# Phase A: per-group layer-norm statistics pipelined into the tanh, transpose and projection loop, with value evacuation moved to ScalarE

A Trainium2 kernel in raw Bass, reviewed for correctness before it was run.

## The reference

~~~python
import numpy as np
import jax
import jax.numpy as jnp
def _softmax(x, axis=-1):
    return jax.nn.softmax(x, axis=axis)
def _gelu(x):
    return jax.nn.gelu(x, approximate=True)
def _silu(x):
    return jax.nn.silu(x)
def _sigmoid(x):
    return jax.nn.sigmoid(x)
def _layernorm(x, axis=-1, eps=1e-05):
    m = jnp.mean(x, axis=axis, keepdims=True)
    v = jnp.var(x, axis=axis, keepdims=True)
    return (x - m) / jnp.sqrt(v + eps)
def _scatter_add(tgt, idx, src, axis=0):
    return tgt.at[idx].add(src)
def _segment_sum(src, seg, n):
    return jax.ops.segment_sum(src, seg, n)
kernel_name = 'mk_seq_preln_d2_jaxref_r4_398adb'
def setup_inputs(seed: int=0):
    np.random.seed(seed)
    _w = jnp.asarray
    def _L0_attn_setup():
        import jax, jax.numpy as jnp
        import numpy as np
        B, L, D, H = (4, 1024, 256, 16)
        LN_EPS = 1e-05
        def _gated_delta_rule(q, k, v, lam, beta, d):
            def step(S, inp):
                k_t, v_t, q_t = inp
                S = lam * S
                u = beta * (v_t - jnp.einsum('kv,k->v', S, k_t))
                S = S + k_t[:, None] * u[None, :]
                o = jnp.einsum('kv,k->v', S, q_t)
                return (S, o)
            def scan_one(k_h, v_h, q_h):
                S0 = jnp.zeros((d, d), dtype=q.dtype)
                _, o = jax.lax.scan(step, S0, (k_h, v_h, q_h))
                return o
            return jax.vmap(scan_one)(k, v, q)
        key = jax.random.key(seed)
        k0, k1 = jax.random.split(key, 2)
        x = jax.random.normal(k0, (B, L, D), dtype=jnp.float32)
        W = jax.random.normal(k1, (D, D), dtype=jnp.float32) / jnp.sqrt(D).astype(jnp.float32)
        ln_gamma = jnp.ones((D,), dtype=jnp.float32)
        ln_beta = jnp.zeros((D,), dtype=jnp.float32)
        eta = jnp.asarray(0.01, dtype=jnp.float32)
        lam_logit = jnp.asarray(np.log(0.99) - np.log(0.01), dtype=jnp.float32)
        return {'x': x, 'W': W, 'ln_gamma': ln_gamma, 'ln_beta': ln_beta, 'eta': eta, 'lam_logit': lam_logit}
    _L0_attn_in = _L0_attn_setup()
    def _L0_ffn_setup():
        import jax, jax.numpy as jnp
        import numpy as np
        H = 256
        I = 128
        E = 8
        TOPK = 2
        NGROUP = 4
        TOPKG = 2
        SCALE = 1.0
        B, S = (4, 256)
        def _gate(xf, gate_weight, bias):
            T = xf.shape[0]
            logits = xf @ gate_weight.T
            scores = jax.nn.sigmoid(logits)
            scores_for_choice = scores + bias[None, :]
            gsz = E // NGROUP
            grp = scores_for_choice.reshape(T, NGROUP, gsz)
            group_scores = jax.lax.top_k(grp, 2)[0].sum(-1)
            _, group_idx = jax.lax.top_k(group_scores, TOPKG)
            rows = jnp.arange(T)[:, None]
            group_mask = jnp.zeros((T, NGROUP), xf.dtype).at[rows, group_idx].set(1.0)
            score_mask = jnp.broadcast_to(group_mask[:, :, None], (T, NGROUP, gsz)).reshape(T, E)
            tmp_scores = jnp.where(score_mask > 0, scores_for_choice, 0.0)
            _, topk_idx = jax.lax.top_k(tmp_scores, TOPK)
            topk_weight = jnp.take_along_axis(scores, topk_idx, axis=1)
            if TOPK > 1:
                topk_weight = topk_weight / (topk_weight.sum(-1, keepdims=True) + 1e-20)
            topk_weight = topk_weight * SCALE
            return (topk_idx, topk_weight)
        key = jax.random.key(seed)
        k0, k1, k2, k3, k4 = jax.random.split(key, 5)
        return {'hidden_states': jax.random.normal(k0, (B, S, H), jnp.float32), 'gate_weight': jax.random.normal(k1, (E, H), jnp.float32) * (1.0 / np.sqrt(H)), 'e_score_correction_bias': jnp.zeros((E,), jnp.float32), 'gate_proj': jax.random.normal(k2, (E, I, H), jnp.float32) * 0.02, 'up_proj': jax.random.normal(k3, (E, I, H), jnp.float32) * 0.02, 'down_proj': jax.random.normal(k4, (E, H, I), jnp.float32) * 0.02}
    _L0_ffn_in = _L0_ffn_setup()
    def _L1_attn_setup():
        import jax, jax.numpy as jnp
        import numpy as np
        B, T, E, H = (2, 512, 256, 16)
        D = E // H
        key = jax.random.key(seed)
        k = jax.random.split(key, 6)
        return {'x': jax.random.normal(k[0], (B, T, E), dtype=jnp.float32), 'w_att_val': jax.random.normal(k[1], (H, D, D), dtype=jnp.float32) * (6.0 / D) ** 0.5, 'wv_w': jax.random.normal(k[2], (E, E), dtype=jnp.float32) * E ** (-0.5), 'wv_b': jnp.zeros((E,), dtype=jnp.float32), 'out_w': jax.random.normal(k[3], (E, E), dtype=jnp.float32) * E ** (-0.5), 'out_b': jnp.zeros((E,), dtype=jnp.float32)}
    _L1_attn_in = _L1_attn_setup()
    def _L1_ffn_setup():
        import jax, jax.numpy as jnp
        import numpy as np
        DIM = 256
        HIDDEN = 768
        SCALE = 1.0 / 127.0
        def _dequant(w_int, dtype):
            return w_int.astype(dtype) * jnp.asarray(SCALE, dtype)
        key = jax.random.key(seed)
        k_x, k_g, k_u, k_d = jax.random.split(key, 4)
        x = jax.random.normal(k_x, (4, 512, DIM), dtype=jnp.float32)
        w_gate = jax.random.randint(k_g, (HIDDEN, DIM), -127, 128, dtype=jnp.int32)
        w_up = jax.random.randint(k_u, (HIDDEN, DIM), -127, 128, dtype=jnp.int32)
        w_down = jax.random.randint(k_d, (DIM, HIDDEN), -127, 128, dtype=jnp.int32)
        return {'x': x, 'w_gate': w_gate, 'w_up': w_up, 'w_down': w_down}
    _L1_ffn_in = _L1_ffn_setup()
    _d = {'L0_attn_x': _L0_attn_in['x'], 'L0_attn_W': _L0_attn_in['W'], 'L0_attn_ln_gamma': _L0_attn_in['ln_gamma'], 'L0_attn_ln_beta': _L0_attn_in['ln_beta'], 'L0_attn_eta': _L0_attn_in['eta'], 'L0_attn_lam_logit': _L0_attn_in['lam_logit'], 'L0_ffn_gate_weight': _L0_ffn_in['gate_weight'], 'L0_ffn_e_score_correction_bias': _L0_ffn_in['e_score_correction_bias'], 'L0_ffn_gate_proj': _L0_ffn_in['gate_proj'], 'L0_ffn_up_proj': _L0_ffn_in['up_proj'], 'L0_ffn_down_proj': _L0_ffn_in['down_proj'], 'L1_attn_w_att_val': _L1_attn_in['w_att_val'], 'L1_attn_wv_w': _L1_attn_in['wv_w'], 'L1_attn_wv_b': _L1_attn_in['wv_b'], 'L1_attn_out_w': _L1_attn_in['out_w'], 'L1_attn_out_b': _L1_attn_in['out_b'], 'L1_ffn_w_gate': _L1_ffn_in['w_gate'], 'L1_ffn_w_up': _L1_ffn_in['w_up'], 'L1_ffn_w_down': _L1_ffn_in['w_down']}
    _x0 = _d['L0_attn_x']
    _d['L0_attn_x'] = jax.random.normal(jax.random.fold_in(jax.random.key(seed), 1), (2, 2048, 256), dtype=_x0.dtype)
    del _x0
    return _d
def reference(L0_attn_x, L0_attn_W, L0_attn_ln_gamma, L0_attn_ln_beta, L0_attn_eta, L0_attn_lam_logit, L0_ffn_gate_weight, L0_ffn_e_score_correction_bias, L0_ffn_gate_proj, L0_ffn_up_proj, L0_ffn_down_proj, L1_attn_w_att_val, L1_attn_wv_w, L1_attn_wv_b, L1_attn_out_w, L1_attn_out_b, L1_ffn_w_gate, L1_ffn_w_up, L1_ffn_w_down):
    def _L0_attn_ref(x, W, ln_gamma, ln_beta, eta, lam_logit):
        import jax, jax.numpy as jnp
        import numpy as np
        B, L, D, H = (4, 1024, 256, 16)
        LN_EPS = 1e-05
        def _gated_delta_rule(q, k, v, lam, beta, d):
            def step(S, inp):
                k_t, v_t, q_t = inp
                S = lam * S
                u = beta * (v_t - jnp.einsum('kv,k->v', S, k_t))
                S = S + k_t[:, None] * u[None, :]
                o = jnp.einsum('kv,k->v', S, q_t)
                return (S, o)
            def scan_one(k_h, v_h, q_h):
                S0 = jnp.zeros((d, d), dtype=q.dtype)
                _, o = jax.lax.scan(step, S0, (k_h, v_h, q_h))
                return o
            return jax.vmap(scan_one)(k, v, q)
        Bx, Lx, Dx = x.shape
        d = Dx // H
        lam = jax.nn.sigmoid(lam_logit)
        beta = eta * (1.0 - lam) / d
        x_act = jnp.tanh(x)
        static_out = jnp.einsum('bld,ed->ble', x_act, W)
        def to_heads(t):
            return t.reshape(Bx, Lx, H, d).transpose(0, 2, 1, 3).reshape(Bx * H, Lx, d)
        q = to_heads(x_act)
        k = q
        v = to_heads(static_out)
        o = _gated_delta_rule(q, k, v, lam, beta, d)
        o_dyn = o.reshape(Bx, H, Lx, d).transpose(0, 2, 1, 3).reshape(Bx, Lx, Dx)
        y = static_out + o_dyn
        mu = jnp.mean(y, axis=-1, keepdims=True)
        var = jnp.mean(jnp.square(y - mu), axis=-1, keepdims=True)
        return (y - mu) * jax.lax.rsqrt(var + LN_EPS) * ln_gamma + ln_beta
    def _L0_ffn_ref(hidden_states, gate_weight, e_score_correction_bias, gate_proj, up_proj, down_proj):
        import jax, jax.numpy as jnp
        import numpy as np
        H = 256
        I = 128
        E = 8
        TOPK = 2
        NGROUP = 4
        TOPKG = 2
        SCALE = 1.0
        B, S = (4, 256)
        def _gate(xf, gate_weight, bias):
            T = xf.shape[0]
            logits = xf @ gate_weight.T
            scores = jax.nn.sigmoid(logits)
            scores_for_choice = scores + bias[None, :]
            gsz = E // NGROUP
            grp = scores_for_choice.reshape(T, NGROUP, gsz)
            group_scores = jax.lax.top_k(grp, 2)[0].sum(-1)
            _, group_idx = jax.lax.top_k(group_scores, TOPKG)
            rows = jnp.arange(T)[:, None]
            group_mask = jnp.zeros((T, NGROUP), xf.dtype).at[rows, group_idx].set(1.0)
            score_mask = jnp.broadcast_to(group_mask[:, :, None], (T, NGROUP, gsz)).reshape(T, E)
            tmp_scores = jnp.where(score_mask > 0, scores_for_choice, 0.0)
            _, topk_idx = jax.lax.top_k(tmp_scores, TOPK)
            topk_weight = jnp.take_along_axis(scores, topk_idx, axis=1)
            if TOPK > 1:
                topk_weight = topk_weight / (topk_weight.sum(-1, keepdims=True) + 1e-20)
            topk_weight = topk_weight * SCALE
            return (topk_idx, topk_weight)
        Bv, Sv, Hv = hidden_states.shape
        xf = hidden_states.reshape(-1, Hv).astype(jnp.float32)
        topk_idx, topk_weight = _gate(xf, gate_weight.astype(jnp.float32), e_score_correction_bias.astype(jnp.float32))
        y = jnp.zeros_like(xf)
        for e in range(E):
            combine_w = jnp.where(topk_idx == e, topk_weight, 0.0).sum(-1)
            g = xf @ gate_proj[e].T
            u = xf @ up_proj[e].T
            o = jax.nn.silu(g) * u @ down_proj[e].T
            y = y + combine_w[:, None] * o
        return y.reshape(Bv, Sv, Hv)
    def _L1_attn_ref(x, w_att_val, wv_w, wv_b, out_w, out_b):
        import jax, jax.numpy as jnp
        import numpy as np
        B, T, E, H = (2, 512, 256, 16)
        D = E // H
        b, t, e = x.shape
        h, d, _ = w_att_val.shape
        x_h = x.reshape(b, t, h, d).transpose(0, 2, 1, 3)
        xw = jnp.einsum('bhtd,hde->bhte', x_h, w_att_val)
        att = jnp.einsum('bhte,bhse->bhts', xw, x_h) / jnp.sqrt(jnp.asarray(d, x.dtype))
        att = jax.nn.softmax(att, axis=-1)
        vx = x @ wv_w.T + wv_b
        vx = vx.reshape(b, t, h, d).transpose(0, 2, 1, 3)
        o = jnp.einsum('bhts,bhsd->bhtd', att, vx)
        o = o.transpose(0, 2, 1, 3).reshape(b, t, e)
        return o @ out_w.T + out_b
    def _L1_ffn_ref(x, w_gate, w_up, w_down):
        import jax, jax.numpy as jnp
        import numpy as np
        DIM = 256
        HIDDEN = 768
        SCALE = 1.0 / 127.0
        def _dequant(w_int, dtype):
            return w_int.astype(dtype) * jnp.asarray(SCALE, dtype)
        wg = _dequant(w_gate, x.dtype)
        wu = _dequant(w_up, x.dtype)
        wd = _dequant(w_down, x.dtype)
        gate = jnp.einsum('bsd,hd->bsh', x, wg)
        up = jnp.einsum('bsd,hd->bsh', x, wu)
        h = jax.nn.silu(gate) * up
        return jnp.einsum('bsh,dh->bsd', h, wd)
    x = L0_attn_x
    x = x + _L0_attn_ref(_layernorm(x, axis=-1), L0_attn_W, L0_attn_ln_gamma, L0_attn_ln_beta, L0_attn_eta, L0_attn_lam_logit)
    x = x + _L0_ffn_ref(_layernorm(x, axis=-1), L0_ffn_gate_weight, L0_ffn_e_score_correction_bias, L0_ffn_gate_proj, L0_ffn_up_proj, L0_ffn_down_proj)
    x = x + _L1_attn_ref(_layernorm(x, axis=-1), L1_attn_w_att_val, L1_attn_wv_w, L1_attn_wv_b, L1_attn_out_w, L1_attn_out_b)
    x = x + _L1_ffn_ref(_layernorm(x, axis=-1), L1_ffn_w_gate, L1_ffn_w_up, L1_ffn_w_down)
    return x
_drawn_inputs = setup_inputs
def setup_inputs(seed=0):
    import zlib
    import numpy as np
    out = dict(_drawn_inputs(seed))
    spreads = {'L0_attn_ln_gamma': (1.0, 0.2),
     'L0_attn_ln_beta': (0.0, 0.1),
     'L0_ffn_e_score_correction_bias': (0.0, 0.8),
     'L1_attn_wv_b': (0.0, 0.1),
     'L1_attn_out_b': (0.0, 0.1)}
    factors = {'L0_ffn_gate_weight': 7.122,
     'L0_ffn_gate_proj': 6.071,
     'L0_ffn_up_proj': 5.973,
     'L0_ffn_down_proj': 6.006}
    for name, (base, spread) in spreads.items():
        noise = np.random.default_rng([zlib.crc32(name.encode()), seed]).standard_normal(out[name].shape)
        drawn = base * np.exp(spread * noise) if base else spread * noise
        out[name] = jnp.asarray(drawn.astype(out[name].dtype))
    for name, factor in factors.items():
        out[name] = (out[name] * factor).astype(out[name].dtype)
    return out
~~~

## The kernel before

This version passed the check below.

Parts that the change does not touch are left out, as marked.

~~~python
import numpy as np
import concourse.bass as bass
from concourse import mybir
from contextlib import ExitStack
P = 128
ALU = mybir.AluOpType
ACT = mybir.ActivationFunctionType
AX = mybir.AxisListType
F32 = mybir.dt.float32
BF16 = mybir.dt.bfloat16
I32 = mybir.dt.int32
F32R = mybir.dt.float32r
B, L, D, H = 2, 2048, 256, 16
d = D // H
BL = B * L
NT = BL // P
TPB = L // P
KC = D // P
GT = 4
NG = NT // GT
GTOK = GT * P
EPS = 1e-5
C = 8
VG = 4
VW = d // VG
NQ = L // (P // (B * H))
QB = NQ // C
SEG = 256
NSEG = L // SEG
QT = SEG // 4
QBLK = QT // C
SR = SEG // 4
NE, I_E = 8, 128
NGRP = 4
HID = 768
HC = HID // P
FSCALE = 1.0 / 127.0
MAGIC = float(0x5F3759DF)
class Chain:
    def __init__(self, eng, sem):
        self.eng, self.sem, self.n = eng, sem, 0
    def link(self, ins):
        self.n += 1
        ins.then_inc(self.sem, 1)
        self.eng.wait_ge(self.sem, self.n)
    def clear(self):
        self.eng.sem_clear(self.sem)
        self.n = 0
def rstd(dve, ch, mv, ve, ti, tj, t, rs, nm):
    ch.link(dve.tensor_scalar(ve, mv[:, :, 1], EPS, None, ALU.add))
    ch.link(dve.tensor_scalar(ti, ve.bitcast(I32), 1, None, ALU.arith_shift_right))
    ch.link(dve.tensor_scalar(tj, ti, -1.0, MAGIC, ALU.mult, ALU.add))
    r = tj.bitcast(F32)
    for step in range(3):
        ch.link(dve.tensor_tensor(t, r, r, ALU.mult))
        ch.link(dve.scalar_tensor_tensor(t, t, -0.5, ve, ALU.mult, ALU.mult))
        ch.link(dve.scalar_tensor_tensor(rs, t, 1.5, r, ALU.add, ALU.mult))
        r = rs
    return dve.scalar_tensor_tensor(nm, mv[:, :, 0], -1.0, rs, ALU.mult, ALU.mult)
def phase_a(nc, T, x_in, wT_in, kh, vh):
    X, ident = T["X"], T["ident"]
    with ExitStack() as c:
        sb = lambda n, s, dt=F32: c.enter_context(nc.sbuf_tensor("a_" + n, s, dt))
        sem = lambda n: c.enter_context(nc.semaphore("a_" + n))
        wT = sb("wT", [P, KC, D])
        st = sb("st", [P, NT, 6]); mv = sb("mv", [P, NT, 2])
        ve = sb("ve", [P, NT]); ti = sb("ti", [P, NT], I32); tj = sb("tj", [P, NT], I32); tt = sb("tt", [P, NT])
        rs = sb("rs", [P, NT]); nm = sb("nm", [P, NT])
        xa = sb("xa", [P, 2, GT, D]); xaT = sb("xaT", [P, 2, KC, GTOK]); vs = sb("vs", [P, 2, GT, D])
        psT = c.enter_context(nc.psum_tensor("a_psT", [P, 2, KC, GTOK], F32))
        psV = c.enter_context(nc.psum_tensor("a_psV", [P, 2, GT, D], F32))
        x_loaded = [sem(f"x_loaded{g}") for g in range(NG)]
        w_loaded = sem("w_loaded")
        chain = sem("chain"); stats = sem("stats")
        tanh_done = sem("tanh_done"); turned = sem("turned"); turned_kept = sem("turned_kept")
        v_done = sem("v_done"); v_kept = sem("v_kept")
        k_stored = [sem(f"k_stored{i}") for i in range(2)]
        v_stored = [sem(f"v_stored{i}") for i in range(2)]
        block = c.enter_context(nc.Block())
        @block.sync
        def _(sp):
            xt = x_in.rearrange("(n p) c -> p n c", p=P)
            sp.dma_start(X[:, 0:GT], xt[:, 0:GT]).then_inc(x_loaded[0], 16)
            sp.dma_start(wT[:], wT_in.rearrange("(k p) n -> p k n", p=P)).then_inc(w_loaded, 16)
            sp.dma_start(ident[:], T["ident_in"]).then_inc(w_loaded, 16)
            for g in range(1, NG):
                sp.dma_start(X[:, GT * g:GT * (g + 1)], xt[:, GT * g:GT * (g + 1)]).then_inc(x_loaded[g], 16)
            with sp.Fori(0, NG // 2) as i:
                for par in range(2):
                    g = 2 * i + par
                    sp.wait_ge(tanh_done, g * GT + GT)
                    for j in range(GT):
                        t0 = g * GTOK + j * P
                        sp.dma_start(kh[:, bass.ds(t0, P), :].rearrange("h t e -> t h e"),
                                     xa[:, par, j].rearrange("p (h e) -> p h e", h=H)).then_inc(k_stored[par], 16)
                    sp.wait_ge(v_kept, g + 1)
                    for j in range(GT):
                        t0 = g * GTOK + j * P
                        sp.dma_start(vh[:, bass.ds(t0, P), :].rearrange("h t e -> t h e"),
                                     vs[:, par, j].rearrange("p (h e) -> p h e", h=H)).then_inc(v_stored[par], 16)
            for par in range(2):
                sp.wait_ge(k_stored[par], NG // 2 * GT * 16 + GT * 16)
                sp.wait_ge(v_stored[par], NG // 2 * GT * 16 + GT * 16)
        @block.vector
        def _(dve):
            for par in range(2):
                dve.sem_inc(v_stored[par], GT * 16)
            ch = Chain(dve, chain)
            for g in range(NG):
                dve.wait_ge(x_loaded[g], 16)
                for n in range(GT * g, GT * g + GT):
                    last = nc.vector.bn_stats(st[:, n], X[:, n])
                ch.link(last)
                for n in range(GT * g, GT * g + GT):
                    last = nc.vector.bn_aggr(mv[:, n], st[:, n])
            ch.link(last)
            rstd(nc.vector, ch, mv[:], ve[:], ti[:], tj[:], tt[:], rs[:], nm[:]).then_inc(stats, 1)
            with dve.Fori(0, NG // 2) as i:
                for par in range(2):
                    g = 2 * i + par
                    dve.wait_ge(turned, g + 1)
                    nc.vector.tensor_copy(xaT[:, par], psT[:, par]).then_inc(turned_kept, 1)
                    dve.wait_ge(v_done, g + 1)
                    dve.wait_ge(v_stored[par], i * (GT * 16) + GT * 16)
                    nc.vector.tensor_copy(vs[:, par], psV[:, par]).then_inc(v_kept, 1)
        @block.scalar
        def _(act):
            for par in range(2):
                act.sem_inc(k_stored[par], GT * 16)
            act.wait_ge(stats, 1)
            with act.Fori(0, NG // 2) as i:
                for par in range(2):
                    g = 2 * i + par
                    act.wait_ge(k_stored[par], i * (GT * 16) + GT * 16)
                    act.wait_ge(turned_kept, g + 1)
                    for j in range(GT):
                        n = g * GT + j
                        nc.scalar.activation(xa[:, par, j], X[:, bass.ds(n, 1), :].rearrange("p a c -> p (a c)"), ACT.Tanh,
                                             bias=nm[:, bass.ds(n, 1)], scale=rs[:, bass.ds(n, 1)]).then_inc(tanh_done, 1)
        @block.tensor
        def _(pe):
            pe.sem_inc(turned_kept, 2)
            pe.wait_ge(w_loaded, 32)
            with pe.Fori(0, NG // 2) as i:
                for par in range(2):
                    g = 2 * i + par
                    pe.wait_ge(tanh_done, g * GT + GT)
                    pe.wait_ge(turned_kept, g + 1)
                    for k in range(KC):
                        for j in range(GT):
                            last = nc.tensor.transpose(psT[:, par, k, j * P:(j + 1) * P],
                                                       xa[:, par, j, k * P:(k + 1) * P], ident[:])
                    last.then_inc(turned, 1)
                    pe.wait_ge(turned_kept, g + 3)
                    for j in range(GT):
                        for k in range(KC):
                            last = nc.tensor.matmul(psV[:, par, j], xaT[:, par, k, j * P:(j + 1) * P], wT[:, k],
                                                    start=(k == 0), stop=(k == KC - 1))
                    last.then_inc(v_done, 1)
def head_quarters(ap, b):
    return ap[:, b * L:(b + 1) * L].rearrange("h (q t) e -> h q (t e)", q=L // NQ)
def phase_b(nc, T, eta_in, logit_in, kh, vh, kd, kt, tm, vg, w1):
    lam_c = T["lam_c"]
    with ExitStack() as c:
        sb = lambda n, s, dt=F32: c.enter_context(nc.sbuf_tensor("b_" + n, s, dt))
        sem = lambda n: c.enter_context(nc.semaphore("b_" + n))
        HB = QB // 2
        HQ = NQ // 2
        SQ = NQ // 8
        OWN = (2, 4)
        rows = [i for i in range(1, C) if i not in OWN]
        Kq = sb("Kq", [P, NQ, d]); Vq = sb("Vq", [P, NQ, d]); S1 = sb("S1", [P, NQ * d])
        prod = sb("prod", [P, 2, HB * (C - 1) * d]); own = sb("own", [P, HB * max(OWN) * d])
        sq = sb("sq", [P, 2, SQ, d])
        N = sb("N", [P, QB, C, C]); Tm = sb("Tm", [P, QB, C, C])
        ksq = sb("ksq", [P, NQ])
        s_in = sb("s_in", [P, 2]); s_t = sb("s_t", [P, 4])
        pw = sb("pw", [P, C]); pwK = sb("pwK", [P, C]); cN = sb("cN", [P, C, C])
        scal_loaded = sem("scal_loaded"); k_loaded = [sem(f"k_loaded{hf}") for hf in range(2)]; v_loaded = sem("v_loaded")
        chain = sem("chain"); pchain = sem("pchain")
        expz = sem("expz"); zeroed = sem("zeroed"); powers = sem("powers")
        prod_ready = sem("prod_ready"); prod_used = sem("prod_used"); sq_ready = sem("sq_ready"); sq_used = sem("sq_used")
        vg_ready = sem("vg_ready"); vg_stored = sem("vg_stored")
        kd_ready = sem("kd_ready"); kt_ready = sem("kt_ready"); tm_ready = sem("tm_ready"); w1_ready = sem("w1_ready")
# ... lines 185 to 225 left out
        def _(act):
            a = nc.scalar
            act.wait_ge(scal_loaded, 32)
            a.activation(s_t[:, 0:1], s_in[:, 0:1], ACT.Exp, scale=-1.0).then_inc(expz, 1)
            act.wait_ge(v_loaded, 32)
            a.activation(S1[:].rearrange("p (g t w) -> p g t w", g=VG, w=VW),
                         Vq[:].rearrange("p t (g w) -> p g t w", g=VG), ACT.Copy).then_inc(vg_ready, 1)
            act.wait_ge(k_loaded[1], 32)
            act.wait_ge(powers, 1)
            act.wait_ge(vg_ready, 1)
            for i in range(C):
                last = a.activation(Vq[:].rearrange("p (n i) e -> p n i e", i=C)[:, :, i], Kb[:, :, i], ACT.Copy, scale=pw[:, i:i + 1])
            last.then_inc(kd_ready, 1)
            for i in range(NQ // SQ):
# ... lines 240 to 243 left out
            for i in range(C):
                last = a.activation(S1[:].rearrange("p (n i e) -> p n i e", i=C, e=d)[:, :, i], Kb[:, :, i], ACT.Copy, scale=pwK[:, i:i + 1])
            last.then_inc(kt_ready, 1)
        @block.gpsimd
        def _(pool):
# ... lines 249 to 255 left out
            for hf in range(2):
                pool.wait_ge(k_loaded[hf], 32)
                for i in rows:
# ... lines 259 to 261 left out
                    m += 1
        @block.vector
        def _(dve):
            v = nc.vector
            ch = Chain(dve, chain)
            dve.wait_ge(expz, 1)
# ... lines 268 to 286 left out
            for hf in range(2):
# ... lines 288 to 300 left out
                for i in range(1, C):
                    t = own[:, 0:HB * i * i].rearrange("p (n j k) -> p n j k", n=HB, j=i)
                    ch.link(v.tensor_tensor(t, N[:, nb, i:i + 1, 0:i].to_broadcast([P, HB, i, i]),
                                            Tm[:, nb, 0:i, 0:i].rearrange("p n k j -> p n j k"), ALU.mult))
                    ins = v.tensor_reduce(Tm[:, nb, i, 0:i], t, AX.X, ALU.add, negate=True)
                    if i < C - 1:
                        ch.link(ins)
# ... lines 308 to 312 left out
def phase_c(nc, T, W, kd, kt, tm, vg, vh, w1, ug, yd, xp, qp, vx):
    X, ident, lam_c = T["X"], T["ident"], T["lam_c"]
    with ExitStack() as c:
        sb = lambda n, s, dt=F32: c.enter_context(nc.sbuf_tensor("c_" + n, s, dt))
        ps = lambda n, s: c.enter_context(nc.psum_tensor("c_" + n, s, F32))
        sem = lambda n: c.enter_context(nc.semaphore("c_" + n))
# ... lines 319 to 325 left out
        Y = sb("Y", [P, GT, D]); xn = sb("xn", [P, GT, D]); xnT = sb("xnT", [P, KC, GTOK])
        st = sb("st", [P, GT, 6]); mv = sb("mv", [P, GT, 2])
        ve = sb("ve", [P, GT]); ti = sb("ti", [P, GT], I32); tj = sb("tj", [P, GT], I32); tt = sb("tt", [P, GT])
        rs = [sb(f"rs{i}", [P, GT]) for i in range(3)]; nm = [sb(f"nm{i}", [P, GT]) for i in range(3)]
        gw = sb("gw", [P, KC, NE]); wg = sb("wg", [P, KC, NE, I_E]); wu = sb("wu", [P, KC, NE, I_E]); wd = sb("wd", [P, NE, D])
        ez = sb("ez", [P, GT, NE]); e1 = sb("e1", [P, GT, NE]); sco = sb("sco", [P, GT, NE]); sfc = sb("sfc", [P, GT, NE])
# ... lines 332 to 337 left out
        vst = sb("vst", [P, H, GT, 32])
        psT = ps("psT", [P, KC, GTOK]); psGU = ps("psGU", [P, 2, GTOK]); psB = ps("psB", [P, 2, GTOK]); psY = ps("psY", [P, GT, D])
        seg_loaded = [sem(f"seg_loaded{q}") for q in range(4)]
        u_stored = [sem(f"u_stored{q}") for q in range(4)]
# ... lines 342 to 344 left out
        stats1 = sem("stats1"); normed1 = sem("normed1"); x1_done = sem("x1_done")
        stats2 = sem("stats2"); normed2 = sem("normed2"); turned = sem("turned"); turned_kept = sem("turned_kept")
        logits = sem("logits"); exp_done = sem("exp_done"); weights = sem("weights")
        gu_done = sem("gu_done"); gu_kept = sem("gu_kept"); wb_done = sem("wb_done"); wb_kept = sem("wb_kept")
        h_done = sem("h_done"); down_done = sem("down_done")
        stats3 = sem("stats3"); stats3_seen = sem("stats3_seen"); x2_seen = sem("x2_seen"); normed3 = sem("normed3"); turned3 = sem("turned3"); turned3_kept = sem("turned3_kept")
        q_done = sem("q_done"); v_done = sem("v_done"); v_kept = sem("v_kept"); staged = sem("staged")
        high = sem("high"); rested = sem("rested"); mid = sem("mid"); low_done = sem("low_done"); d_stored = sem("d_stored")
        WLOADS = 16 * 13
        D_SHARE = 16 * 7 * B
# ... lines 355 to 357 left out
        def _(sp):
# ... lines 359 to 401 left out
            def store_operands(u):
                sp.wait_ge(v_kept, u + 1)
                sp.wait_ge(low_done, u + 1)
                for b in range(B):
# ... lines 406 to 417 left out
            for q in range(4):
                load_quarter(0, q)
            for dst, src in ((gam, W["gamma"]), (bet, W["beta"]), (gbias, W["bias"])):
                sp.dma_start(dst[:], src.to_broadcast([P, src.shape[1]])).then_inc(w_loaded, 16)
            sp.dma_start(low[:].rearrange("p i j -> p (i j)"), W["low"].to_broadcast([P, NE * NE])).then_inc(w_loaded, 16)
# ... lines 423 to 430 left out
            after_segment(1)
            with sp.Fori(2, NSEG) as s:
                after_segment(s)
                store_operands(s - 2)
# ... lines 435 to 440 left out
            sp.wait_ge(d_stored, NSEG * D_SHARE + D_SHARE)
        @block.vector
        def _(dve):
            v = nc.vector
            ch = Chain(dve, chain)
            S3 = S[:].rearrange("p (w k) -> p w k", w=VW)
# ... lines 447 to 455 left out
            def block_step(s, q, i):
                t = slice(C * i, C * i + C)
                u = ub[:, q, t]
                HW = VW // 2
# ... lines 460 to 470 left out
                if i == QBLK - 1:
                    dve.wait_ge(chain, ch.n)
                    dve.sem_inc(quarter_done, 1)
                    behind[:] = [0, 0]
            def stats(src, i, signal):
                for j in range(GT):
                    last = v.bn_stats(st[:, j], src(j))
                ch.link(last)
                for j in range(GT):
                    last = v.bn_aggr(mv[:, j], st[:, j])
                ch.link(last)
                rstd(v, ch, mv[:], ve[:], ti[:], tj[:], tt[:], rs[i][:], nm[i][:]).then_inc(signal, 1)
            def ranks(x, n, out):
                ge, gt = cge[:, :, 0:n, 0:n], cgt[:, :, 0:n, 0:n]
# ... lines 485 to 507 left out
            def slot(u, n):
                if n == 0:
                    dve.wait_ge(y_loaded, u * (16 * B) + 16 * B)
                    stats(lambda j: Y[:, j], 0, stats1)
                if n == 1:
                    dve.wait_ge(x1_done, u + 1)
                    stats(lambda j: X4[:, j // 2, bass.ds(2 * u + j % 2, 1)].rearrange("p a c -> p (a c)"), 1, stats2)
                if n == 2:
                    dve.wait_ge(exp_done, u + 1)
                    gate()
                if n == 3:
# ... lines 519 to 521 left out
                    dve.wait_ge(moe_done, u + 2)
                    dve.sem_inc(x2_seen, 1)
                    stats(lambda j: X4[:, j // 2, bass.ds(2 * u + j % 2, 1)].rearrange("p a c -> p (a c)"), 2, stats3)
            def segment(s, slots):
                for q in range(4):
# ... lines 527 to 534 left out
            SLOTS = [7, 12, 16, 31]
            ch.link(v.memset(ones[:], 1.0))
            dve.sem_inc(moe_done, 1)
            ch.link(v.memset(S[:], 0.0))
            segment(0, False)
            with dve.Fori(1, NSEG) as s:
                dve.wait_ge(w_loaded, WLOADS)
                ch.clear()
                segment(s, True)
            dve.wait_ge(w_loaded, WLOADS)
            ch.clear()
            for n in range(4):
                slot(NSEG - 1, n)
        def loops(eng, body):
            with eng.Fori(0, NSEG) as u:
                body(u)
        @block.gpsimd
        def _(pool):
# ... lines 553 to 555 left out
            g_.memset(vst[:, :, :, d:d + 1], 1.0).then_inc(staged, 1)
            ch.clear()
            pool.wait_ge(w_loaded, WLOADS)
            def operands(u):
# ... lines 560 to 566 left out
            def group(u):
# ... lines 568 to 577 left out
                for e in range(NE):
# ... lines 579 to 582 left out
                    g_.tensor_tensor(hh[:, e % 2], sg[:, e % 2], uu[:, e % 2], ALU.mult).then_inc(h_done, 1)
                ch.clear()
                operands(u)
            loops(pool, group)
        @block.scalar
        def _(act):
            a = nc.scalar
            act.sem_inc(d_stored, D_SHARE)
            act.wait_ge(staged, 1)
            def operands(u):
                act.wait_ge(stats3, u + 1)
                act.sem_inc(stats3_seen, 1)
                for j in range(GT):
                    xj = X4[:, j // 2, bass.ds(2 * u + j % 2, 1)].rearrange("p a c -> p (a c)")
                    last = a.activation(xn[:, j], xj, ACT.Identity, bias=nm[2][:, j:j + 1], scale=rs[2][:, j:j + 1])
                last.then_inc(normed3, 1)
                act.wait_ge(turned3, u + 1)
                a.activation(xnT[:], psT[:], ACT.Copy).then_inc(turned3_kept, 1)
                act.wait_ge(d_stored, u * D_SHARE + D_SHARE)
                a.activation(part[:, 0, 0], psT[:], ACT.Copy).then_inc(high, 1)
                act.wait_ge(q_done, u + 1)
                a.activation(qf[:], psGU[:], ACT.Copy)
                a.activation(part[:, 1, 0], psGU[:], ACT.Copy).then_inc(high, 1)
                for i in range(2):
                    act.wait_ge(rested, u * 2 + (i + 1))
                    a.activation(part[:, i, 1], rest[:, i], ACT.Copy).then_inc(mid, 1)
                act.wait_ge(v_done, u + 1)
                a.activation(vst[:, :, :, 0:d].rearrange("p h t e -> p t h e"),
                             psB[:].rearrange("p a (j h e) -> p (a j) h e", h=H, e=d), ACT.Copy).then_inc(v_kept, 1)
            def group(u):
                act.wait_ge(stats1, u + 1)
                for j in range(GT):
                    last = a.activation(Y[:, j], Y[:, j], ACT.Identity, bias=nm[0][:, j:j + 1], scale=rs[0][:, j:j + 1])
                last.then_inc(normed1, 1)
                act.wait_ge(stats2, u + 1)
                for j in range(GT):
                    xj = X4[:, j // 2, bass.ds(2 * u + j % 2, 1)].rearrange("p a c -> p (a c)")
                    last = a.activation(xn[:, j], xj, ACT.Identity, bias=nm[1][:, j:j + 1], scale=rs[1][:, j:j + 1])
                last.then_inc(normed2, 1)
                act.wait_ge(turned, u + 1)
                a.activation(xnT[:], psT[:], ACT.Copy).then_inc(turned_kept, 1)
                act.wait_ge(logits, u + 1)
                a.activation(ez[:], psT[:, 0, 0:GT * NE].rearrange("p (t e) -> p t e", e=NE), ACT.Exp, scale=-1.0).then_inc(exp_done, 1)
                for e in range(NE):
                    act.wait_ge(gu_done, u * NE + (e + 1))
                    if e >= 2:
                        act.wait_ge(h_done, u * NE + (e - 1))
                    a.activation(sg[:, e % 2], psGU[:, 0], ACT.Silu)
                    a.activation(uu[:, e % 2], psGU[:, 1], ACT.Copy).then_inc(gu_kept, 1)
                    act.wait_ge(wb_done, u * NE + (e + 1))
                    a.activation(wb[:, e % 2], psB[:, e % 2], ACT.Copy).then_inc(wb_kept, 1)
                operands(u)
            loops(act, group)
        @block.tensor
        def _(pe):
            t = nc.tensor
            pe.wait_ge(w_loaded, WLOADS)
            psV = psB[:].rearrange("p a (j c) -> p (a j) c", c=D)
            def operands(u):
                pe.wait_ge(normed3, u + 1)
                for k in range(KC):
                    for j in range(GT):
                        last = t.transpose(psT[:, k, j * P:(j + 1) * P], xn[:, j, k * P:(k + 1) * P], ident[:])
                last.then_inc(turned3, 1)
                pe.wait_ge(turned3_kept, u + 1)
                for k in range(KC):
                    last = t.matmul(psGU[:, k], wa[:, k], xnT[:, k], start=True, stop=True)
                last.then_inc(q_done, 1)
                for j in range(GT):
                    for k in range(KC):
                        t.matmul(psV[:, j], xnT[:, k, j * P:(j + 1) * P], wv[:, k], start=(k == 0), stop=False)
                    last = t.matmul(psV[:, j], ones[:], vbias[:], start=False, stop=True)
                last.then_inc(v_done, 1)
            def group(u):
                pe.wait_ge(normed2, u + 1)
                pe.wait_ge(moe_done, u + 1)
                for k in range(KC):
                    for j in range(GT):
                        last = t.transpose(psT[:, k, j * P:(j + 1) * P], xn[:, j, k * P:(k + 1) * P], ident[:])
                last.then_inc(turned, 1)
                pe.wait_ge(turned_kept, u + 1)
                for j in range(GT):
                    for k in range(KC):
                        last = t.matmul(psT[:, 0, j * NE:(j + 1) * NE], xnT[:, k, j * P:(j + 1) * P], gw[:, k],
                                        start=(k == 0), stop=(k == KC - 1))
                last.then_inc(logits, 1)
# ... lines 669 to 675 left out
                def spread(e):
# ... lines 677 to 680 left out
                    for j in range(GT):
                        last = t.matmul(psB[:, e % 2, j * P:(j + 1) * P], wt[:, j, e:e + 1].to_broadcast([P, P]), ident[:],
                                        start=True, stop=True)
                    last.then_inc(wb_done, 1)
                def down(e):
                    pe.wait_ge(h_done, u * NE + (e + 1))
                    for j in range(GT):
                        last = t.matmul(psY[:, j], hh[:, e % 2, j * P:(j + 1) * P], wd[:, e],
                                        start=(e == 0 and j % 2 == 0), stop=(e == NE - 1), skip_group_check=True)
                    last.then_inc(down_done, 1)
                for e in range(NE):
# ... lines 692 to 698 left out
NH = B * H
KR = 6 * d
SPLIT_Q = (0, 0, 0, 1, 1, 2)
SPLIT_X = (0, 1, 2, 0, 1, 0)
RING = 4
KT = L // P
QC = 512
NQC = L // QC
MB = 3
LEAD = 8
def phase_e(nc, T, W, xp, qp, vx):
    ident, O2 = T["ident"], T["O2"]
    with ExitStack() as c:
        sb = lambda n, s, dt=F32: c.enter_context(nc.sbuf_tensor("e_" + n, s, dt))
        ps = lambda n, s: c.enter_context(nc.psum_tensor("e_" + n, s, F32))
        sem = lambda n: c.enter_context(nc.semaphore("e_" + n))
        wi = sb("wi", [P, 3, KC * HID], I32)
        XS = [sb(f"XS{i}", [P, L], BF16) for i in range(RING)]
        QS = [sb(f"QS{i}", [P, L], BF16) for i in range(RING)]
# ... lines 718 to 722 left out
        MT = [sb(f"MT{i}", [P, 3, 32], BF16) for i in range(2)]
# ... lines 724 to 733 left out
        SHARE = 16 * 12
        MT_OF = KT * NQC
        TURN_KT = 2
        TURN_AT = (TURN_KT + LEAD + 1) * NQC
        def place(c):
            return c if c < TURN_AT else c + 1
        def heads(body):
            def run(eng):
                body(0, 0)
                with eng.Fori(0, NH // RING - 1) as i:
                    for k in range(RING):
                        body(i * RING + (1 + k), (1 + k) % RING)
# ... lines 746 to 751 left out
        def _(sp):
# ... lines 753 to 784 left out
            heads(head)(sp)
        @block.vector
        def _(dve):
            v = nc.vector
            ch = Chain(dve, chain)
            v.memset(M3[:], 0.0)
# ... lines 791 to 798 left out
            def tile_max(n, r, t):
# ... lines 800 to 802 left out
                if t == KT - 1:
                    dve.wait_ge(max_used, n * MT_OF + MT_OF)
                    if is_there(n - 1):
                        dve.wait_ge(m_split, n)
                    v.tensor_reduce(mneg[:], mx[r % 2][:], AX.X, ALU.max, negate=True).then_inc(m_whole, 1)
            def turn_max(n, r):
                dve.wait_ge(m_split, n + 1)
# ... lines 810 to 821 left out
            for t in range(LEAD):
                tile_max(1, 1, t)
                if t == 0:
                    turn_max(0, 0)
            ch.clear()
            def head(n, r):
                for kt in range(KT):
# ... lines 829 to 833 left out
                    if kt == TURN_KT and is_there(n - 1):
                        norm(n - 1)
                ch.clear()
            heads(head)(dve)
            norm(NH - 1)
        @block.gpsimd
        def _(pool):
# ... lines 841 to 847 left out
            def head(n, r):
# ... lines 849 to 854 left out
                g_.tensor_tensor(M3[:, 2, 0:KT], mr[:], M3[:, 1, 0:KT], ALU.subtract).then_inc(m_split, 1)
                ch.clear()
                if isinstance(n, int) and n == 0:
                    convert_weights()
            heads(head)(pool)
        @block.scalar
        def _(act):
            a = nc.scalar
            def keep_output(n, r):
                act.wait_ge(av_done, n * KT + KT)
                a.activation(oT[r % 2][:], psO[:], ACT.Copy).then_inc(o_kept, 1)
            def head(n, r):
                for kt in range(KT):
                    if not isinstance(n, int) or n * KT + kt >= 2:
                        act.wait_ge(av_done, n * KT + (kt - 1))
                    for half in range(2):
                        act.wait_ge(scores, n * (2 * KT) + (2 * kt + half + 1))
                        a.activation(Pt[kt % 2][:, half * 2 * QC:(half + 1) * 2 * QC], psS[half][:].rearrange("p a c -> p (a c)"),
                                     ACT.Exp, scale=float(d) ** -0.5).then_inc(exp_done, 1)
                    if kt == 0 and is_there(n - 1):
                        keep_output(n - 1, r + 1)
# ... lines 876 to 878 left out
        def _(pe):
            t_ = nc.tensor
            def for_max(n, r, t, q):
# ... lines 882 to 892 left out
                t_.matmul(psM[at % MB][:], QS[r % RING][0:KR, t * P:(t + 1) * P], XS[r % RING][0:KR, q * QC:(q + 1) * QC],
                          start=True, stop=True).then_inc(max_ready, 1)
            def for_exp(n, r, kt, half, wait):
                if wait is not None:
                    pe.wait_ge(exp_done, wait)
                for q in range(2):
                    q0 = (half * 2 + q) * QC
                    last = t_.matmul(psS[half][:, q], XS[r % RING][:, kt * P:(kt + 1) * P], QS[r % RING][:, q0:q0 + QC],
                                     start=True, stop=True)
                last.then_inc(scores, 1)
            def times_values(n, r, kt):
# ... lines 904 to 954 left out
def phase_f(nc, T, W, out):
    X, ident, O2, wg, wu, wd = T["X"], T["ident"], T["O2"], T["wg"], T["wu"], T["wd"]
    with ExitStack() as c:
        sb = lambda n, s, dt=F32: c.enter_context(nc.sbuf_tensor("f_" + n, s, dt))
        ps = lambda n, s: c.enter_context(nc.psum_tensor("f_" + n, s, F32))
        sem = lambda n: c.enter_context(nc.semaphore("f_" + n))
        ow = sb("ow", [P, KC, D]); obias = sb("obias", [P, D])
        ot = sb("ot", [P, GT, D]); otT = sb("otT", [P, KC, GTOK]); xn = sb("xn", [P, GT, D])
        xh = sb("xh", [P, 2, KC, GTOK], F32R)
        st = sb("st", [P, GT, 6]); mv = sb("mv", [P, GT, 2])
        ve = sb("ve", [P, GT]); ti = sb("ti", [P, GT], I32); tj = sb("tj", [P, GT], I32); tt = sb("tt", [P, GT])
        rs = sb("rs", [P, GT]); nm = sb("nm", [P, GT])
        sg = sb("sg", [P, 2, GTOK]); hf = sb("hf", [P, 2, GTOK]); hp = sb("hp", [P, 2, 2, GTOK], F32R)
        yo = sb("yo", [P, GT, D])
        psT = ps("psT", [P, KC, GTOK]); psY = ps("psY", [P, GT, D])
        psG = [ps(f"psG{i}", [P, GTOK]) for i in range(2)]; psU = [ps(f"psU{i}", [P, GTOK]) for i in range(2)]
        psP = psT[:].rearrange("p k (j c) -> p (k j) c", c=D)
        w_loaded = sem("w_loaded"); chain = sem("chain")
        gathered = sem("gathered"); turned_o = sem("turned_o"); kept_o = sem("kept_o"); biased = sem("biased"); projected = sem("projected")
        stats = sem("stats"); normed = sem("normed"); turned = sem("turned"); high = sem("high"); low = sem("low")
        g_done = sem("g_done"); silu_done = sem("silu_done"); h_done = sem("h_done"); hh_done = sem("hh_done"); hl_done = sem("hl_done")
        down_done = sem("down_done"); y_done = sem("y_done"); stored = sem("stored")
        block = c.enter_context(nc.Block())
        GB = NG // B
        def groups(eng, first, step):
            o2 = lambda b, i: O2[:, b * H:(b + 1) * H, bass.ds(i * GT, GT), :]
            first(0, o2(0, 0))
            for b in range(B):
                with eng.Fori(0, GB - 1) as i:
                    step(i + b * GB, (i + (b * GB + 1), o2(b, i + 1)))
                step(b * GB + GB - 1, ((b + 1) * GB, o2(b + 1, 0)) if b < B - 1 else None)
        @block.sync
        def _(sp):
            sp.dma_start(ow[:], W["owT"].rearrange("(k p) n -> p k n", p=P)).then_inc(w_loaded, 16)
            sp.dma_start(obias[:], W["out_b"].to_broadcast([P, D])).then_inc(w_loaded, 16)
            with sp.Fori(0, NG) as g:
                sp.wait_ge(y_done, g + 2)
                sp.dma_start(out[bass.ds(g * GTOK, GTOK)].rearrange("(j p) c -> p j c", p=P), yo[:]).then_inc(stored, 16)
            sp.wait_ge(stored, NG * 16 + 16)
        @block.gpsimd
        def _(pool):
            pool.wait_ge(w_loaded, 32)
            with pool.Fori(0, NG) as g:
                xs = X[:, bass.ds(g * GT, GT)]
                nc.gpsimd.tensor_tensor(xs, xs, obias[:].unsqueeze(1).to_broadcast([P, GT, D]), ALU.add).then_inc(biased, 1)
        @block.scalar
        def _(act):
            a = nc.scalar
            def gather(g, o2):
                a.activation(ot[:].rearrange("p t (h e) -> p t h e", h=H), o2.rearrange("p h t e -> p t h e"), ACT.Copy).then_inc(gathered, 1)
            def keep(g):
                act.wait_ge(turned_o, g + 1)
                a.activation(otT[:], psT[:], ACT.Copy).then_inc(kept_o, 1)
            def norm(g):
                act.wait_ge(stats, g + 1)
                for j in range(GT):
                    last = a.activation(xn[:, j], X[:, bass.ds(g * GT + j, 1)].rearrange("p a c -> p (a c)"), ACT.Identity,
                                        bias=nm[:, j:j + 1], scale=rs[:, j:j + 1])
                last.then_inc(normed, 1)
            def round_high(g):
                act.wait_ge(turned, g + 1)
                a.activation(xh[:, 0], psT[:], ACT.Copy).then_inc(high, 1)
            def first(g, o2):
                gather(g, o2)
# ... lines 1019 to 1021 left out
            def step(g, after):
                for m in range(HC):
                    act.wait_ge(g_done, g * HC + (m + 1))
                    a.activation(sg[:, m % 2], psG[m % 2][:], ACT.Silu, scale=FSCALE).then_inc(silu_done, 1)
                    if after and m == HC - 1:
                        round_high(after[0])
                    act.wait_ge(h_done, g * HC + (m + 3))
                    act.wait_ge(down_done, g * HC + (m + 1))
                    a.activation(hp[:, m % 2, 0], hf[:, m % 2], ACT.Copy).then_inc(hh_done, 1)
                    if after and m == 0:
                        gather(*after)
# ... lines 1033 to 1038 left out
        def _(dve):
# ... lines 1040 to 1044 left out
            def residual(g):
# ... lines 1046 to 1051 left out
                return last
            def moments(g, after_stats):
                ch.link(after_stats)
                for j in range(GT):
                    last = v.bn_aggr(mv[:, j], st[:, j])
                ch.link(last)
                rstd(v, ch, mv[:], ve[:], ti[:], tj[:], tt[:], rs[:], nm[:]).then_inc(stats, 1)
            def round_low(g):
                dve.wait_ge(high, g + 1)
                v.tensor_tensor(xh[:, 1], psT[:], xh[:, 0], ALU.subtract).then_inc(low, 1)
            def first(g, o2):
                moments(g, residual(g))
# ... lines 1064 to 1140 left out
def build(nc, a, out):
    scratch = lambda n, s, dt=F32: nc.dram_tensor(n, s, dt, kind="Internal").ap()
    with ExitStack() as c:
        sb = lambda n, s, dt=F32: c.enter_context(nc.sbuf_tensor(n, s, dt))
        T = {"ident_in": a["ident"]}
# ... lines 1146 to 1188 left out
def kernel(**inputs):
# ... lines 1190 to 1193 left out
    args = {n[3:]: nc.dram_tensor(n, v.shape, mybir.dt.from_np(v.dtype), kind="ExternalInput").ap() for n, v in arrays.items()}
    out = nc.dram_tensor("out", (BL, D), F32, kind="ExternalOutput").ap()
# ... lines 1196 to 1199 left out
~~~

## The change

The first phase used to compute the layer-norm statistics of all 32 row tiles before any tanh could start. This version computes them one group of four tiles at a time, two groups ahead, so that ScalarE starts after the first group and VectorE does the later statistics inside the main loop. The PSUM copy of the projected values moves from VectorE to ScalarE, interleaved with the tanh calls. The statistics buffers shrink to one group, and the input loads alternate over two semaphores.

~~~diff
--- before.py
+++ after.py
@@ -62,15 +62,15 @@
     with ExitStack() as c:
         sb = lambda n, s, dt=F32: c.enter_context(nc.sbuf_tensor("a_" + n, s, dt))
         sem = lambda n: c.enter_context(nc.semaphore("a_" + n))
         wT = sb("wT", [P, KC, D])
-        st = sb("st", [P, NT, 6]); mv = sb("mv", [P, NT, 2])
-        ve = sb("ve", [P, NT]); ti = sb("ti", [P, NT], I32); tj = sb("tj", [P, NT], I32); tt = sb("tt", [P, NT])
-        rs = sb("rs", [P, NT]); nm = sb("nm", [P, NT])
+        st = sb("st", [P, GT, 6]); mv = sb("mv", [P, GT, 2])
+        ve = sb("ve", [P, GT]); ti = sb("ti", [P, GT], I32); tj = sb("tj", [P, GT], I32); tt = sb("tt", [P, GT])
+        rs = [sb(f"rs{i}", [P, GT]) for i in range(2)]; nm = [sb(f"nm{i}", [P, GT]) for i in range(2)]
         xa = sb("xa", [P, 2, GT, D]); xaT = sb("xaT", [P, 2, KC, GTOK]); vs = sb("vs", [P, 2, GT, D])
         psT = c.enter_context(nc.psum_tensor("a_psT", [P, 2, KC, GTOK], F32))
         psV = c.enter_context(nc.psum_tensor("a_psV", [P, 2, GT, D], F32))
-        x_loaded = [sem(f"x_loaded{g}") for g in range(NG)]
+        x_loaded = [sem(f"x_loaded{i}") for i in range(2)]
         w_loaded = sem("w_loaded")
         chain = sem("chain"); stats = sem("stats")
         tanh_done = sem("tanh_done"); turned = sem("turned"); turned_kept = sem("turned_kept")
         v_done = sem("v_done"); v_kept = sem("v_kept")
@@ -79,13 +79,15 @@
         block = c.enter_context(nc.Block())
         @block.sync
         def _(sp):
             xt = x_in.rearrange("(n p) c -> p n c", p=P)
-            sp.dma_start(X[:, 0:GT], xt[:, 0:GT]).then_inc(x_loaded[0], 16)
+            for g in range(2):
+                sp.dma_start(X[:, GT * g:GT * (g + 1)], xt[:, GT * g:GT * (g + 1)]).then_inc(x_loaded[g], 16)
             sp.dma_start(wT[:], wT_in.rearrange("(k p) n -> p k n", p=P)).then_inc(w_loaded, 16)
             sp.dma_start(ident[:], T["ident_in"]).then_inc(w_loaded, 16)
-            for g in range(1, NG):
-                sp.dma_start(X[:, GT * g:GT * (g + 1)], xt[:, GT * g:GT * (g + 1)]).then_inc(x_loaded[g], 16)
+            for g in range(2, NG):
+                sp.wait_ge(x_loaded[g % 2], g // 2 * 16)
+                sp.dma_start(X[:, GT * g:GT * (g + 1)], xt[:, GT * g:GT * (g + 1)]).then_inc(x_loaded[g % 2], 16)
             with sp.Fori(0, NG // 2) as i:
                 for par in range(2):
                     g = 2 * i + par
                     sp.wait_ge(tanh_done, g * GT + GT)
@@ -102,42 +104,59 @@
                 sp.wait_ge(k_stored[par], NG // 2 * GT * 16 + GT * 16)
                 sp.wait_ge(v_stored[par], NG // 2 * GT * 16 + GT * 16)
         @block.vector
         def _(dve):
-            for par in range(2):
-                dve.sem_inc(v_stored[par], GT * 16)
+            v = nc.vector
             ch = Chain(dve, chain)
-            for g in range(NG):
-                dve.wait_ge(x_loaded[g], 16)
-                for n in range(GT * g, GT * g + GT):
-                    last = nc.vector.bn_stats(st[:, n], X[:, n])
+            def moments(g, par, i):
+                dve.wait_ge(x_loaded[par], i * 16 + 16)
+                for j in range(GT):
+                    last = v.bn_stats(st[:, j], X[:, bass.ds(g * GT + j, 1)].rearrange("p a c -> p (a c)"))
                 ch.link(last)
-                for n in range(GT * g, GT * g + GT):
-                    last = nc.vector.bn_aggr(mv[:, n], st[:, n])
-            ch.link(last)
-            rstd(nc.vector, ch, mv[:], ve[:], ti[:], tj[:], tt[:], rs[:], nm[:]).then_inc(stats, 1)
-            with dve.Fori(0, NG // 2) as i:
+                for j in range(GT):
+                    last = v.bn_aggr(mv[:, j], st[:, j])
+                ch.link(last)
+                rstd(v, ch, mv[:], ve[:], ti[:], tj[:], tt[:], rs[par][:], nm[par][:]).then_inc(stats, 1)
+            def pair(i, more):
                 for par in range(2):
                     g = 2 * i + par
                     dve.wait_ge(turned, g + 1)
-                    nc.vector.tensor_copy(xaT[:, par], psT[:, par]).then_inc(turned_kept, 1)
-                    dve.wait_ge(v_done, g + 1)
-                    dve.wait_ge(v_stored[par], i * (GT * 16) + GT * 16)
-                    nc.vector.tensor_copy(vs[:, par], psV[:, par]).then_inc(v_kept, 1)
+                    v.tensor_copy(xaT[:, par], psT[:, par]).then_inc(turned_kept, 1)
+                    if more:
+                        moments(g + 2, par, i + 1)
+                ch.clear()
+            for par in range(2):
+                moments(par, par, 0)
+            with dve.Fori(0, NG // 2 - 1) as i:
+                pair(i, True)
+            pair(NG // 2 - 1, False)
         @block.scalar
         def _(act):
+            a = nc.scalar
             for par in range(2):
                 act.sem_inc(k_stored[par], GT * 16)
-            act.wait_ge(stats, 1)
-            with act.Fori(0, NG // 2) as i:
-                for par in range(2):
-                    g = 2 * i + par
-                    act.wait_ge(k_stored[par], i * (GT * 16) + GT * 16)
-                    act.wait_ge(turned_kept, g + 1)
-                    for j in range(GT):
-                        n = g * GT + j
-                        nc.scalar.activation(xa[:, par, j], X[:, bass.ds(n, 1), :].rearrange("p a c -> p (a c)"), ACT.Tanh,
-                                             bias=nm[:, bass.ds(n, 1)], scale=rs[:, bass.ds(n, 1)]).then_inc(tanh_done, 1)
+                act.sem_inc(v_stored[par], GT * 16)
+            def keys(g, par, i):
+                act.wait_ge(stats, g + 1)
+                act.wait_ge(k_stored[par], i * (GT * 16) + GT * 16)
+                act.wait_ge(turned_kept, g + 1)
+                for j in range(GT):
+                    a.activation(xa[:, par, j], X[:, bass.ds(g * GT + j, 1), :].rearrange("p a c -> p (a c)"), ACT.Tanh,
+                                 bias=nm[par][:, j:j + 1], scale=rs[par][:, j:j + 1]).then_inc(tanh_done, 1)
+            def values(g, par, i):
+                act.wait_ge(v_done, g + 1)
+                act.wait_ge(v_stored[par], i * (GT * 16) + GT * 16)
+                a.activation(vs[:, par], psV[:, par], ACT.Copy).then_inc(v_kept, 1)
+            keys(0, 0, 0)
+            with act.Fori(0, NG // 2 - 1) as i:
+                keys(2 * i + 1, 1, i)
+                values(2 * i, 0, i)
+                keys(2 * i + 2, 0, i + 1)
+                values(2 * i + 1, 1, i)
+            i = NG // 2 - 1
+            keys(2 * i + 1, 1, i)
+            values(2 * i, 0, i)
+            values(2 * i + 1, 1, i)
         @block.tensor
         def _(pe):
             pe.sem_inc(turned_kept, 2)
             pe.wait_ge(w_loaded, 32)
~~~

## The check

The check is the build for the chip, then a run in the instruction-level simulator with its race detector on. The run must end, and the outputs must be finite and agree with the reference within bounds. The ways it can end:

A. it passes
B. a data race: two accesses to the same memory (SBUF, PSUM or DRAM) that nothing orders, a PSUM bank conflict among them
C. a semaphore race: a wait that different increments can meet, or an increment or clear that is not ordered with a wait and can change what the wait sees
D. deadlock or hang: instructions wait on each other for ever, whether the build finds the cycle, the simulator stops, or the run times out
E. NaN or inf turns up in an output or on the way
F. wrong values: finite, but they differ from the reference by more than the check allows
G. a read of memory that was never written or still holds another tile's data, or an access out of bounds
H. the build refuses the kernel: no space, an operand or instruction that the hardware rules do not allow, or a check of the builder such as low-precision accumulation
I. the chip stops the program with an error

## The review, before the run

Constants: NT = 32, GT = 4, NG = 8. The VectorE and ScalarE loops each make NG // 2 - 1 = 3 trips, with a peeled tail.

**The `chain` semaphore on VectorE (least trusted).** `Chain.link` counts in Python: `self.n += 1`, then `self.eng.wait_ge(self.sem, self.n)`. A `Fori` body is traced once, so its wait constants are fixed. Unless the body itself clears both before its first link, they are right on every trip only if the semaphore enters each trip at the value `ch.n` had when the body was traced.

- One call of `moments` makes 14 links: one after `bn_stats`, one after `bn_aggr`, and 3 + 3·3 in `rstd`. The final `nm` instruction goes to `stats` and is not linked.
- The prologue `for par in range(2): moments(par, par, 0)` leaves `ch.n` at 28 and the semaphore at 28. No clear follows before `with dve.Fori(0, NG // 2 - 1) as i:`.
- The body is therefore traced with waits for 29 to 56. On trip 0 the semaphore climbs from 28 to 56 and every wait is met.
- `pair` then runs `ch.clear()`, which sets the semaphore to 0.
- On trip 1 the last `bn_stats` of `moments(g + 2, par, i + 1)` raises it to 1, but the traced instruction still waits for 29. VectorE alone increments `chain`, and it is the engine that is waiting, so the wait is never met.

Elsewhere the file avoids this. Phase C clears as the loop body opens, before `segment(s, True)`. Its pool code clears before `loops(pool, group)`. Phase E clears before `heads(head)(dve)` as well as at the end of `head`.

Once VectorE stops, `stats` stays at 4. ScalarE reaches `keys(2 * i + 2, 0, i + 1)` on trip 1, which is group 4, and waits for `stats` >= 5. TensorE and the sync engine's stores then starve.

**Other places checked:**

- `x_loaded`: the sync engine waits for `g // 2 * 16` before reusing a semaphore, so one load per semaphore is in flight. The `i * 16 + 16` wait can only be met by the right load.
- `rs[par]`, `nm[par]`: these are rewritten for group g+2 after `dve.wait_ge(turned, g + 1)`. TensorE signals that after `tanh_done` covers group g, so the tanh reads are over.
- `st`, `mv`, `ve`, `ti`, `tj`, `tt`: VectorE alone uses them. Read-after-write is linked, and the unlinked `nm` read of `mv` precedes a later linked `bn_stats` in program order.
- `psV[par]`: ScalarE now empties it. `values(g)` precedes `keys(g + 2)` in ScalarE order, and TensorE needs that tanh before its matmuls of group g+2. The copy is finished by then.
- `psT[par]` and `xaT[par]`: still ordered by `turned` and `turned_kept`. TensorE's initial increment of 2 is unchanged.
- PSUM: `psT` and `psV` each take 4 banks, 2 per parity. All 8 are used and parities do not share a bank.
- `v_stored`: the initial 64 now comes from ScalarE, the engine that waits on it. The final sync wait for 320 still balances.
- `vs` and `xa`: reuse waits for all four stores of the previous use.
- Clear ordering: each chain increment is waited on before the clear, so trip 0 shows no semaphore race.
- ScalarE and TensorE on trip 0: `stats` reaches 4, `keys` for groups 1 and 2 proceed, and no cycle exists there.
- Numerics: the same formula per tile as before. Shapes, dtypes and the dynamic slices match forms already used in phase C.

The fault is a stall on the second trip, before any output is written. No earlier race or illegal operand was found.

A 2%, B 2%, C 4%, D 88%, E 1%, F 1%, G 1%, H 1%, I 0%

Forecast: D.

## The result

The version deadlocked.

~~~text
DeadlockException: Deadlock detected!
simulate(): machine quiescent with 49 timeline(s) still parked — deadlock:
  core 0 I-12307: parked on SemWait { wait: SyncWait { sync_type: semaphore, id: 104, ant_name: Some("a_stats"), wait_mode: sem_ge_reg, wait_value: None, wait_reg: Some("Activation_tmp_472") }, receive_overhead_ns: 4 }
  core 0 I-151: parked on SemWait { wait: SyncWait { sync_type: semaphore, id: 109, ant_name: Some("a_v_kept"), wait_mode: sem_ge_reg, wait_value: None, wait_reg: Some("SP_tmp_148") }, receive_overhead_ns: 0 }
  core 0 I-292: parked on SemWait { wait: SyncWait { sync_type: semaphore, id: 103, ant_name: Some("a_chain"), wait_mode: sem_ge_imm, wait_value: Some(29), wait_reg: None }, receive_overhead_ns: 7 }
  core 0 I-293: parked on DeviceAcquire { device: Engine { engine: DVE, component: WAIT_STAGE }, role: OTHER, parts: DeviceParts { mask: 65535, mode: 0 } }
  core 0 I-294: parked on DeviceAcquire { device: Engine { engine: DVE, component: WAIT_STAGE }, role: OTHER, parts: DeviceParts { mask: 65535, mode: 0 } }
  core 0 I-295: parked on DeviceAcquire { device: Engine { engine: DVE, component: WAIT_STAGE }, role: OTHER, parts: DeviceParts { mask: 65535, mode: 0 } }
  core 0 I-297: parked on DeviceAcquire { device: Engine { engine: DVE, component: WAIT_STAGE }, role: OTHER, parts: DeviceParts { mask: 65535, mode: 0 } }
  core 0 I-299: parked on DeviceAcquire { device: Engine { engine: DVE, component: WAIT_STAGE }, role: OTHER, parts: DeviceParts { mask: 65535, mode: 0 } }
  core 0 I-301: parked on DeviceAcquire { device: Engine { engine: DVE, component: WAIT_STAGE }, role: OTHER, parts: DeviceParts { mask: 65535, mode: 0 } }
  core 0 I-303: parked on DeviceAcquire { device: Engine { engine: DVE, component: WAIT_STAGE }, role: OTHER, parts: DeviceParts { mask: 65535, mode: 0 } }
  core 0 I-305: parked on DeviceAcquire { device: Engine { engine: DVE, component: WAIT_STAGE }, role: OTHER, parts: DeviceParts { mask: 65535, mode: 0 } }
  core 0 I-313: parked on DeviceAcquire { device: Engine { engine: DVE, component: ISSUE_QUEUE }, role: OTHER, parts: DeviceParts { mask: 65535, mode: 0 } }
  core 0 I-594: parked on DeviceAcquire { device: Engine { engine: PE, component: WAIT_STAGE }, role: OTHER, parts: DeviceParts { mask: 65535, mode: 0 } }
  core 0 I-594: parked on SemWait { wait: SyncWait { sync_type: semaphore, id: 107, ant_name: Some("a_turned_kept"), wait_mode: sem_ge_reg, wait_value: None, wait_reg: Some("PE_tmp_591") }, receive_overhead_ns: 29 }
  core 0 I-595:
~~~

## The repair

A later version passed the same check. Against the failing version:

~~~diff
--- before.py
+++ after.py
@@ -120,18 +120,19 @@
                 for par in range(2):
                     g = 2 * i + par
                     dve.wait_ge(turned, g + 1)
                     v.tensor_copy(xaT[:, par], psT[:, par]).then_inc(turned_kept, 1)
                     if more:
                         moments(g + 2, par, i + 1)
                 ch.clear()
             for par in range(2):
                 moments(par, par, 0)
+            ch.clear()
             with dve.Fori(0, NG // 2 - 1) as i:
                 pair(i, True)
             pair(NG // 2 - 1, False)
         @block.scalar
         def _(act):
             a = nc.scalar
             for par in range(2):
                 act.sem_inc(k_stored[par], GT * 16)
                 act.sem_inc(v_stored[par], GT * 16)
~~~

## Why

**The fault.** The body of VectorE's `with dve.Fori(0, NG // 2 - 1) as i:` is entered with the `chain` semaphore at two different values, while its waits hold fixed numbers.

`Chain` counts in Python: `self.n += 1`, then `self.eng.wait_ge(self.sem, self.n)`. A `Fori` body is traced once, so each such wait keeps one immediate value on every trip. The message agrees: the VectorE wait is `sem_ge_imm`, `wait_value: Some(29)`.

**The arithmetic.**

- One call of `moments` makes 14 links: one after `bn_stats`, one after `bn_aggr`, three at the top of `rstd` and nine in its three steps. The last `rstd` instruction goes to `stats` instead.
- The prologue `moments(par, par, 0)` runs twice. It leaves both `ch.n` and the semaphore at 28, and nothing clears them.
- The loop body is therefore traced with waits for 29 to 56. On trip 0 the semaphore climbs from 28 to 56 and every wait is met.
- `ch.clear()` at the end of `pair` sets the semaphore to 0.
- On trip 1 the first linked `bn_stats` raises it to 1. The wait that follows still asks for 29.

29 is the first number past the prologue's 28, so the printed wait is the first link of the loop body. Trip 0 satisfies it; trip 1 is the first trip that cannot.

**Who waits for whom.** On VectorE the other chain increments of that trip stand after the wait in the same instruction stream, and no other engine increments `chain`. VectorE waits for itself. The other parked engines follow from it:

- ScalarE finishes `keys` for group 3 and `values` for group 2 on its trip 1. In `keys(2 * i + 2, 0, i + 1)`, group 4, it needs `stats` >= 5. VectorE has given 4, and the fifth comes at the end of the `moments` call it is stuck in.
- TensorE transposes group 3 and then needs `turned_kept` >= 6. It stands at 2 + 3 = 5. The sixth is VectorE's copy for group 3, in the `par` = 1 half, after the stuck call.
- The sync engine, storing group 3, needs `v_kept` >= 4. That increment is in `values(2 * i + 1, 1, i)`, which ScalarE issues after the `keys` call it is parked in.

The message names `a_stats`, `a_v_kept` and `a_turned_kept`, as this predicts. The `WAIT_STAGE` and `ISSUE_QUEUE` entries for DVE are instructions held up behind the stuck wait.

**The repair.** It is one line: `ch.clear()` after the prologue and before the loop. `ch.n` and the semaphore are then both 0 at the first entry, the body is traced with waits for 1 to 28, and the clear at the end of `pair` restores 0 for the next trip. This cures the cause, because entry value and traced numbers now agree on every trip. The new clear is also ordered: every chain increment of the prologue has been waited on by its own link. The diff holds no other change, so the rest of the rewritten phase passed unaltered.

Opening the loop body with the clear, as phase C does before `segment(s, True)`, should serve as well (not run).

**Not settled.** The message prints neither the value of `a_chain` nor the trip, and the register waits show no value. The numbers 1, 5, 6 and 4, and trip 1, come from counting the code. The printed message breaks off before all 49 parked timelines are shown.

## On a chip

A chip should hang as well: VectorE would wait for a count that only its own later instructions can supply. This rests on the code and on the Trainium skill's page "Debugging Trainium Hangs", which lists unsatisfiable semaphore waits among the causes of a hang; nothing was run on a chip.

## The review in hindsight

The review forecast D and named the cause. The deciding step was to compare the semaphore at loop entry with the numbers traced into the body: "One call of `moments` makes 14 links", twice gives 28, and so "The body is therefore traced with waits for 29 to 56" while `ch.clear()` sends trip 1 in at 0. The printed wait for 29 agrees with the count of 28 links before the loop.

It also compared this with three other chains in the file: phase C's on VectorE and on the pool engine, and phase E's on VectorE. Phase C clears as its loop body opens, and phase E clears both before `heads(head)(dve)` and at the end of `head`. That showed which line was absent, and the repair adds exactly that line.

The follow-on stall it gave for ScalarE, group 4 waiting for `stats` >= 5, fits the parked `a_stats` wait. Its places judged safe were borne out as far as the check goes, since the repaired version passed with them unchanged.

## What to carry to other kernels

When a semaphore count is kept in Python and its waits are immediates in a loop body traced once, the semaphore must enter every trip at the value the counter had when the body was traced, unless the body itself clears both before its first counted increment. In a change that moves counted work into a loop and leaves a prologue in front, compare the value at the first entry with the value after the clear at the end of the body. Where the prologue leaves the count above zero, a clear only at the end of the body passes the first trip and hangs the second; here one more clear between prologue and loop was the whole repair.
